# A change to a kernel

A Trainium2 kernel in raw Bass. Each change is traced through the code before it is run; then its result is given, and at the end why.

## The inputs

The reference program's inputs, by name, type and shape:

~~~text
L0_attn_hidden_states: float32 [4, 256, 512]
L0_attn_Wq: float32 [4096, 512]
L0_attn_Wk: float32 [1024, 512]
L0_attn_Wv: float32 [1024, 512]
L0_attn_Wo: float32 [512, 4096]
L0_attn_Wg: float32 [4096, 512]
L0_attn_Win: float32 [32, 512]
L0_attn_dt_bias: float32 [32]
L0_attn_A_log_bias: float32 [32]
L0_attn_gnorm_w: float32 [128]
L0_ffn_router_weight: float32 [64, 512]
L0_ffn_router_bias: float32 [64]
L0_ffn_expert_bias: float32 [64, 512]
L1_attn_in_proj_w: float32 [18560, 512]
L1_attn_conv_w: float32 [10240, 1, 4]
L1_attn_conv_b: float32 [10240]
L1_attn_dt_bias: float32 [128]
L1_attn_A_log: float32 [128]
L1_attn_D: float32 [128]
L1_attn_norm_w: float32 [8192]
L1_attn_out_proj_w: float32 [512, 8192]
L1_ffn_A: float32 [64, 16, 512]
L1_ffn_B: float32 [64, 512, 16]
L1_ffn_Wr: float32 [64, 512]
~~~

## The kernel

This version passes the check below. Parts that the changes do not touch are left out, as marked.

~~~python
from contextlib import ExitStack
import numpy as np
import concourse.bass as bass
from concourse import mybir
F32, F32R, BF16 = mybir.dt.float32, mybir.dt.float32r, mybir.dt.bfloat16
ALU = mybir.AluOpType
ACT = mybir.ActivationFunctionType
AX = mybir.AxisListType
ds = bass.ds
P = 128
NB, SEQ, HID = 4, 256, 512
TOK = NB * SEQ
NT = TOK // P
KC = HID // P
SLAB = 512
HALF = TOK // 2
EPS = 1e-5
HEAD = 32
H0, KV0, D0 = 32, 8, 128
# ... lines 20 to 44 left out
def build(nc, d, out):
    K = Core()
    with ExitStack() as ctx:
        K.sems = []
        def sem(name):
            s = ctx.enter_context(nc.semaphore(name))
            K.sems.append(s)
            return s
        def sb(name, shape, dt=F32):
            return ctx.enter_context(nc.sbuf_tensor(name, shape, dt))
        K.X = sb("X", [P, NT, HID])
        K.XTH = sb("XTH", [P, KC, TOK], F32R)
        K.XTL = sb("XTL", [P, KC, TOK], F32R)
        K.SH = [sb(f"slab_hi{i}", [P, KC, SLAB], F32R) for i in range(2)]
        K.SL = [sb(f"slab_lo{i}", [P, KC, SLAB], F32R) for i in range(2)]
        K.RAW = [sb(f"slab_raw{i}", [P, SLAB]) for i in range(KC)]
        K.ident = sb("ident", [P, P])
        K.st6 = sb("stats", [P, NT, 6])
        K.mv = sb("mean_var", [P, NT, 2])
        K.rstd = sb("rstd", [P, NT])
        K.mhalf = sb("minus_half", [P, NT])
        def bank(name):
            return ctx.enter_context(nc.psum_tensor(name, [P, SLAB], F32))
        K.PJ = [bank("proj0"), bank("proj1")]
        K.PT = bank("turned")
        K.PD = bank("decay")
        K.PY = bank("core_y")
        K.PO = bank("core_o")
        K.raw_loaded = [sem(f"raw_loaded{c}") for c in range(KC)]
        K.hi_done, K.lo_done = sem("hi_done"), sem("lo_done")
        K.unit_done = sem("unit_done")
        K.y_ready, K.turned = sem("y_ready"), sem("turned")
        K.ot_hi, K.ot_lo = sem("ot_hi"), sem("ot_lo")
        K.slab = K.unit = K.tile = 0
        S = {n: sem(n) for n in SEMS}
        K.S = S
# ... lines 81 to 86 left out
        with ExitStack() as mem:
            dt0 = mem.enter_context(nc.sbuf_tensor("dt0", [P, NT, P], F32))
# ... lines 89 to 93 left out
        with ExitStack() as mem:
            dt1 = mem.enter_context(nc.sbuf_tensor("dt1", [P, NT, P], F32))
            from_start = mem.enter_context(nc.sbuf_tensor("from_start", [P, NB, P], F32))
            to_end = mem.enter_context(nc.sbuf_tensor("to_end", [P, NB, P], F32))
            K.CW = mem.enter_context(nc.sbuf_tensor("conv_w", [P, (INTER + 2 * G1 * N1) // P, 4], F32))
            K.CB = mem.enter_context(nc.sbuf_tensor("conv_b", [P, (INTER + 2 * G1 * N1) // P], F32))
            decay_phase(nc, K, d, 1, rows[3:5], dt1, from_start, to_end, d["w_bc"][0], SLAB)
            bc_phase(nc, K, d, bc_scratch)
            mixer_phase(nc, K, d, rows[3:5], bc_scratch, dt1, from_start, to_end)
        norm_phase(nc, K, "d", d["w_r1"], True)
        with ExitStack() as mem:
            gates = mem.enter_context(nc.sbuf_tensor("adapter_gates", [P, NT, NE], F32))
# ... lines 106 to 112 stand in the diff
    + ["at_ld", "at_set", "at_rows", "at_ra", "at_rope", "at_vT", "at_v", "at_vTT", "at_xc", "at_pair", "at_e", "at_m",
       "at_mask", "at_y", "at_th", "at_gate", "at_yg", "at_sq", "at_ss", "at_p", "at_x", "at_rl"]
    + ["bc_ld", "bc_a", "bc_tap", "bc_th", "bc_cm", "bc_st0", "bc_st1", "bc_st2", "bc_st3"]
    + ["mx_ld", "mx_set", "mx_bc", "mx_row0", "mx_row1", "mx_a", "mx_tap", "mx_th", "mx_cm", "mx_hsT", "mx_pt", "mx_hs", "mx_o",
# ... lines 117 to 120 left out
def load_chunk(K, sp, n, c, src, width=SLAB):
    sp.wait_ge(K.lo_done, HEAD + KC * n + c - (KC - 1))
    sp.dma_start(K.RAW[c][:, 0:width], src).then_inc(K.raw_loaded[c], 16)
def split_hi(nc, K, act, n, par, c, last_unit, width=SLAB, scale=1.0):
    act.wait_ge(K.raw_loaded[c], HEAD + 16 * (n + 1))
    if c == 0:
        act.wait_ge(K.unit_done, HEAD + last_unit)
    if not isinstance(scale, float):
        alone(act)
    nc.scalar.activation(K.SH[par][:, c, 0:width], K.RAW[c][:, 0:width], ACT.Copy,
                         scale=scale).then_inc(K.hi_done, 1)
def split_lo(nc, K, dve, n, par, c, width=SLAB, scale=None):
    dve.wait_ge(K.hi_done, HEAD + KC * n + c + 1)
    hi = K.SH[par][:, c, 0:width].bitcast(F32)
    if scale is None:
        op = nc.vector.tensor_tensor(K.SL[par][:, c, 0:width], K.RAW[c][:, 0:width], hi, ALU.subtract)
    else:
        op = nc.vector.scalar_tensor_tensor(K.SL[par][:, c, 0:width], K.RAW[c][:, 0:width], scale, hi,
                                            ALU.mult, ALU.subtract)
    op.then_inc(K.lo_done, 1)
def unit(nc, K, pe, par, parts, wait_slab=None, wait_tile=None):
    if wait_slab is not None:
        pe.wait_ge(K.lo_done, HEAD + KC * (wait_slab + 1))
    if wait_tile is not None:
        pe.wait_ge(K.ot_lo, HEAD + wait_tile + 1)
    to = K.PJ[par] if isinstance(par, int) else par
# ... lines 147 to 166 left out
def turn_tile(nc, K, pe, m, src, free, count):
    pe.wait_ge(K.y_ready, HEAD + m + 1)
    pe.wait_ge(free, HEAD + count)
    for r in range(KC):
        tr = nc.tensor.transpose(K.PT[:, r * P:(r + 1) * P], src[:, r * P:(r + 1) * P], K.ident[:, :])
    tr.then_inc(K.turned, 1)
def tile_hi(nc, K, act, m, t, out_unit):
    act.wait_ge(K.turned, HEAD + m + 1)
    act.wait_ge(K.unit_done, HEAD + out_unit)
    nc.scalar.activation(K.OTH[t % 2][:, :, :].rearrange("p r n -> p (r n)"), K.PT[:, :], ACT.Copy).then_inc(K.ot_hi, 1)
def tile_lo(nc, K, dve, m, t):
    dve.wait_ge(K.ot_hi, HEAD + m + 1)
    return nc.vector.tensor_tensor(K.OTL[t % 2][:, :, :].rearrange("p r n -> p (r n)"), K.PT[:, :],
                                   K.OTH[t % 2][:, :, :].rearrange("p r n -> p (r n)").bitcast(F32),
                                   ALU.subtract).then_inc(K.ot_lo, 1)
def setup_phase(nc, K, d):
    S = K.S
    with nc.Block() as block:
# ... lines 185 to 196 stand in the diff
def first_loads(K, sp, n, src, width):
    for c in range(KC):
        load_chunk(K, sp, n, c, src[:, c, :], width)
def first_hi(nc, K, act, n, last_unit, width):
    for c in range(KC):
        split_hi(nc, K, act, n, n % 2, c, last_unit, width=width)
def first_lo(nc, K, dve, n, width):
    for c in range(KC):
        split_lo(nc, K, dve, n, n % 2, c, width=width)
def stream_stats(nc, K, t, sem):
    nc.vector.bn_stats(K.st6[:, t, :], K.X[:, t, :]).then_inc(sem, 1)
def norm_phase(nc, K, v, src, stats_made):
    S = K.S
    stats, aggr, rs, xn, xnT, xh, xl = (S[f"{n}_{v}"] for n in ("stats", "aggr", "rs", "xn", "xnT", "xh", "xl"))
    N, U = K.slab, K.unit
    with ExitStack() as mem:
        ve = mem.enter_context(nc.sbuf_tensor(f"var_eps_{v}", [P, NT], F32))
        XN = [mem.enter_context(nc.sbuf_tensor(f"xn{i}_{v}", [P, HID], F32)) for i in range(4)]
        banks = [K.PJ[0], K.PJ[1], K.PY, K.PO]
        block = mem.enter_context(nc.Block())
        @block.sync
        def _(sp):
            first_loads(K, sp, N, src, P)
        @block.vector
        def _(dve):
            def lo(t):
                dve.wait_ge(xh, HEAD + t + 1)
                cols = slice(t * P, (t + 1) * P)
                nc.vector.tensor_tensor(K.XTL[:, :, cols], banks[t % 4][:, :].rearrange("p (c n) -> p c n", c=KC),
# ... lines 226 to 235 stand in the diff
                nc.vector.tensor_scalar(XN[t % 4][:, :], K.X[:, t, :], K.mv[:, t, 0:1], K.rstd[:, t:t + 1],
                                        ALU.subtract, ALU.mult).then_inc(xn, 1)
                if t >= 3:
# ... lines 239 to 245 stand in the diff
            alone(pool)
            nc.gpsimd.tensor_scalar(ve[:, :], K.mv[:, :, 1], EPS, None, ALU.add).then_inc(rs, 1)
            pool.wait_ge(rs, HEAD + 1)
            alone(pool)
# ... lines 250 to 255 stand in the diff
                for c in range(KC):
                    tr = nc.tensor.transpose(banks[t % 4][:, c * P:(c + 1) * P], XN[t % 4][:, c * P:(c + 1) * P], K.ident[:, :])
                tr.then_inc(xnT, 1)
        @block.scalar
        def _(act):
            first_hi(nc, K, act, N, U, P)
            for t in range(NT):
                act.wait_ge(xnT, HEAD + t + 1)
                nc.scalar.activation(K.XTH[:, :, t * P:(t + 1) * P],
                                     banks[t % 4][:, :].rearrange("p (c n) -> p c n", c=KC), ACT.Copy).then_inc(xh, 1)
def decay_phase(nc, K, d, layer, rows, dtk, from_start, to_end, first, first_width):
    S = K.S
    ld, av, vv, tt, cc, st = (S[f"{n}_{layer}"] for n in ("dt_ld", "dt_a", "dt_v", "dt_T", "dt_c", "dt_st"))
    WIDE = TOK if layer else SEQ
    N, U = K.slab, K.unit
    with ExitStack() as mem:
        def sb(name, shape, dt=F32):
            return mem.enter_context(nc.sbuf_tensor(f"{name}_{layer}", shape, dt))
# ... lines 274 to 287 left out
        def _(sp):
            sp.dma_start(bias[:, :], d[f"dt_bias{layer}"]).then_inc(ld, 16)
            sp.dma_start(alog[:, :], d[f"a_log{layer}"]).then_inc(ld, 16)
# ... lines 291 to 304 left out
            sp.wait_ge(st, HEAD + 16 * (6 if layer else 9))
        @block.tensor
        def _(pe):
            for half in range(2):
                unit(nc, K, pe, half, channel_parts(K, N % 2, 0, half), wait_slab=N)
            use = 0
            for src, exps in ([(q, 0)] if layer == 0 else [(q, 0), (e, 1), (w, 2)]):
# ... lines 312 to 314 left out
                for i in range(2):
                    pe.wait_ge(cc, HEAD + use)
                    for t in range(WIDE // P // 2):
                        at = (WIDE // P // 2) * i + t
                        tr = nc.tensor.transpose(K.PT[:, t * P:(t + 1) * P], src[:, at * P:(at + 1) * P], K.ident[:, :])
                    tr.then_inc(tt, 1)
                    use += 1
        @block.scalar
        def _(act):
            act.wait_ge(ld, HEAD + 32)
            nc.scalar.activation(ea[:, :], alog[:, :], ACT.Exp).then_inc(av, 1)
            for b in range(2 if layer else NB):
                half = b if layer else b // 2
                act.wait_ge(K.unit_done, HEAD + U + half + 1)
                if layer:
                    nc.scalar.activation(z[:, half * HALF:(half + 1) * HALF], K.PJ[half][:, :], ACT.Identity,
                                         bias=bias[:, :]).then_inc(av, 1)
                else:
                    at = slice(b * H0, (b + 1) * H0)
                    nc.scalar.activation(z[at, :], K.PJ[half][at, (b % 2) * SEQ:(b % 2 + 1) * SEQ], ACT.Identity,
                                         bias=bias[at, :]).then_inc(av, 1)
            act.wait_ge(vv, HEAD + 1)
            nc.scalar.activation(e[:, :], dd[:, :], ACT.Exp).then_inc(av, 1)
# ... lines 338 to 343 stand in the diff
                    nc.scalar.activation(split3[k][i][:, :], ((G, R) if i == 0 else (z, dd))[k][:, :], ACT.Copy).then_inc(av, 1)
            if layer:
# ... lines 346 to 367 stand in the diff
            if layer:
                dve.wait_ge(S["bc_ld"], HEAD + 32)
                nc.vector.tensor_scalar(K.CW[:, :, :], K.CW[:, :, :], 0.5, None, ALU.mult)
# ... lines 371 to 404 left out
            first_lo(nc, K, dve, N + 1, first_width)
# ... lines 406 to 411 left out
    K.unit += 2
def attention_phase(nc, K, d, rows, dtk):
    S = K.S
# ... lines 415 to 424 stand in the diff
    pairs = [(b, p) for b in range(NB) for p in range(3)]
    PAIRS = len(pairs)
# ... lines 427 to 433 stand in the diff
        ropeB = [sb(f"ropeB{i}", [P, HALF]) for i in range(2)]
        cos, sin = sb("cos", [P, SEQ]), sb("sin", [P, SEQ])
        XC = [sb(f"xc{i}", [P, REP0, D0]) for i in range(4)]
        EX = [sb(f"ex{i}", [P, REP0, P]) for i in range(2)]
        M = [sb(f"m{i}", [P, REP0, P]) for i in range(4)]
        GT = [sb(f"gate{i}", [P, SLAB]) for i in range(GRING)]
        SQ = [sb(f"sq{i}", [P, SLAB]) for i in range(2)]
# ... lines 441 to 443 left out
        K.OTH = [sb(f"oth{i}", [P, KC, P], F32R) for i in range(2)]
        K.OTL = [sb(f"otl{i}", [P, KC, P], F32R) for i in range(2)]
        RHS = sb("g_rows", [15, NB, REP0, SEQ], BF16)
        LHS = sb("j_rows", [15, 2, TOK], BF16)
        stage = sb("stage", [15, REP0, SEQ])
        rd, nd, md = rows[0], rows[1], rows[2]
        block = mem.enter_context(nc.Block())
        def load_slab(sp, n, kind, g, c):
            if kind == 0:
                load_chunk(K, sp, n, c, d["w_kv"][ds(g, 1), :, c, :].rearrange("g p n -> (g p) n"), 256)
# ... lines 454 to 457 left out
        def _(sp):
# ... lines 459 to 463 left out
            def round_(g, last):
                n = N + 4 * g
                for c in range(KC):
                    load_slab(sp, n + 1, 1, g, c)
                sp.wait_ge(K.unit_done, HEAD + U + SLOTS * g)
                sp.dma_start(RHS[0:3, :, :, :], rd[:, :, ds(REP0 * g, REP0), :]).then_inc(S["at_rows"], 16)
                for k, src in enumerate((nd, md)):
                    sp.dma_start(LHS[3:15, k, :].rearrange("p (b t) -> p b t", b=NB),
                                 src[:, ds(12 * g, 12), :].rearrange("b r t -> r b t")).then_inc(S["at_rows"], 16)
                for j in (2, 3):
                    for c in range(KC):
                        load_slab(sp, n + j, j, g, c)
                if not last:
                    for c in range(KC):
                        load_slab(sp, n + 4, 0, g + 1, c)
            with sp.Fori(0, KV0 - 1) as g:
                round_(g, False)
            round_(KV0 - 1, True)
        @block.tensor
        def _(pe):
            def pair(g, k):
# ... lines 485 to 495 stand in the diff
                pe.wait_ge(S["at_mask"], HEAD + NT * g + t + 1)
                if t % 2:
                    pe.wait_ge(S["at_m"], HEAD + PAIRS * g + 3 * b + 2)
# ... lines 499 to 501 left out
                diag = M[(3 * b + (2 if t % 2 else 0)) % 4]
                for h in range(REP0):
                    o = K.PY[:, h * D0:(h + 1) * D0]
                    mm = nc.tensor.matmul(o, diag[:, h, :], XC[t % 4][:, h, :], start=True, stop=(t % 2 == 0))
                    if t % 2:
                        mm = nc.tensor.matmul(o, M[(3 * b + 1) % 4][:, h, :], XC[(t - 1) % 4][:, h, :], start=False, stop=True)
                mm.then_inc(S["at_y"], 1)
            def round_(g):
                n, m = N + 4 * g, T + NT * g
                for s, (kind, i) in enumerate(units):
                    if s in (4, 5):
# ... lines 513 to 517 left out
                        for t in range(4):
                            tt = 4 * (s - 4) + t
# ... lines 520 to 545 left out
                    elif kind == "q":
                        unit(nc, K, pe, s % 2, channel_parts(K, slot, i % 4, i // 4), wait_slab=w)
                    elif kind == "g":
# ... lines 549 to 551 left out
            with pe.Fori(0, KV0) as g:
                round_(g)
        def hi(act, n, g, j, c):
            u = U if (j == 0) else U + SLOTS * g + ended[j]
            split_hi(nc, K, act, n + j, (N + j) % 2, c, u, width=256 if j in (0, 4) else SLAB,
                     scale=gnorm[:, :] if j == 3 else 1.0)
        def lo(dve, n, j, c):
            split_lo(nc, K, dve, n + j, (N + j) % 2, c, width=256 if j in (0, 4) else SLAB,
                     scale=gnorm[:, :] if j == 3 else None)
        @block.scalar
        def _(act):
            act.wait_ge(S["at_ld"], HEAD + 64)
# ... lines 564 to 571 stand in the diff
                        nc.scalar.activation(V[:, 4 * (s - 4):4 * (s - 4) + 4, :].rearrange("p t n -> p (t n)"), K.PT[:, :],
                                             ACT.Copy).then_inc(S["at_v"], 1)
                    r = s - OFF
                    if r in TURN:
# ... lines 576 to 582 left out
                        nc.scalar.activation(SQ[t % 2][:, :], K.PY[:, :], ACT.Square).then_inc(S["at_sq"], 1)
                    for k in range(PAIRS):
                        if PAIR0[k] == r:
                            act.wait_ge(S["at_pair"], HEAD + PAIRS * g + k + 1)
# ... lines 587 to 595 stand in the diff
                        act.wait_ge(K.unit_done, HEAD + u + s + 1)
                        act.wait_ge(S["at_vTT"], HEAD + 2 * g)
                        nc.scalar.activation(vT[:, i * HALF:(i + 1) * HALF], K.PJ[s % 2][:, :], ACT.Copy).then_inc(S["at_vT"], 1)
                    elif kind == "g":
                        act.wait_ge(K.unit_done, HEAD + u + s + 1)
                        act.wait_ge(K.turned, HEAD + m + before(i) + 1)
                        nc.scalar.activation(GT[i % GRING][:, :], K.PJ[s % 2][:, :], ACT.Tanh, scale=0.5).then_inc(S["at_th"], 1)
            with act.Fori(0, KV0 - 1) as g:
# ... lines 604 to 606 left out
        def _(dve):
            dve.wait_ge(S["at_ld"], HEAD + 64)
            nc.vector.memset(LHS[:, :, :], 1.0)
            for b in range(NB):
                rows_set = nc.vector.tensor_copy(RHS[:, b, :, :], stage[:, :, :])
            rows_set.then_inc(S["at_set"], 1)
# ... lines 613 to 620 stand in the diff
                        tile_lo(nc, K, dve, m + t, t)
                    if r in YSLOT:
                        t = YSLOT.index(r)
                        dve.wait_ge(S["at_y"], HEAD + NT * g + t + 1)
# ... lines 625 to 628 left out
                        nc.vector.tensor_reduce(ss[t % 2][:, :], SQ[t % 2][:, :].rearrange("p (h n) -> p h n", h=REP0),
                                                AX.X, ALU.add).then_inc(S["at_ss"], 1)
                    for k in range(PAIRS):
                        if PAIR0[k] == r:
# ... lines 633 to 639 stand in the diff
                        dve.wait_ge(K.unit_done, HEAD + u + s + 1)
                        dve.wait_ge(S["at_rope"], HEAD + 10 * g + q - 1)
                        src = K.PJ[s % 2][:, :].rearrange("p (b n) -> p b n", b=2)
                        A, B = (x[q % 2][:, :].rearrange("p (b n) -> p b n", b=2) for x in (ropeA, ropeB))
                        h = D0 // 2
                        nc.vector.tensor_tensor(A, src, cos[:, :].unsqueeze(1).broadcast_to([P, 2, SEQ]), ALU.mult)
                        nc.vector.tensor_tensor(B[0:h], src[h:P], sin[h:P, :].unsqueeze(1).broadcast_to([h, 2, SEQ]), ALU.mult)
                        nc.vector.tensor_tensor(B[h:P], src[0:h], sin[0:h, :].unsqueeze(1).broadcast_to([h, 2, SEQ]),
                                                ALU.mult).then_inc(S["at_ra"], 1)
                    elif kind == "g":
# ... lines 650 to 652 left out
                    elif kind == "o":
                        dve.wait_ge(K.unit_done, HEAD + u + s + 1)
                        nc.vector.tensor_tensor(K.X[:, i, :], K.PJ[s % 2][:, :], K.X[:, i, :], ALU.add).then_inc(S["at_x"], 1)
                        if last:
                            dve.wait_ge(S["at_x"], HEAD + NT * g + i + 1)
                            stream_stats(nc, K, i, S["stats_b"])
            with dve.Fori(0, KV0 - 1) as g:
# ... lines 660 to 662 left out
        def _(pool):
            def round_(g):
                m = T + NT * g
                for s, (kind, i) in enumerate(units):
# ... lines 667 to 680 left out
                    for k in range(PAIRS):
                        if PAIR0[k] == r and pairs[k][1] != 1:
                            pool.wait_ge(S["at_m"], HEAD + PAIRS * g + k + 1)
# ... lines 684 to 687 left out
                    for t in range(NT):
                        if YSLOT[t] - 2 == r:
# ... lines 690 to 692 left out
                            nc.gpsimd.tensor_tensor(XC[t % 4][:, :, :], V[:, t:t + 1, :].broadcast_to([P, REP0, D0]),
                                                    bc(dtk[:, t, ds(REP0 * g, REP0)], [P, REP0, D0]), ALU.mult).then_inc(S["at_xc"], 1)
                    if kind == "k" or kind == "q":
# ... lines 696 to 698 left out
                        dst = kT[:, i * HALF:(i + 1) * HALF] if kind == "k" else qT[:, i % 4, (i // 4) * HALF:(i // 4 + 1) * HALF]
                        nc.gpsimd.tensor_tensor(dst, ropeA[q % 2][:, :], ropeB[q % 2][:, :], ALU.add).then_inc(S["at_rope"], 1)
            with pool.Fori(0, KV0) as g:
# ... lines 702 to 705 left out
def router_phase(nc, K, d, layer, gates):
    S = K.S
    ld, av, vv, tt, xs = (S[f"{n}_{layer}"] for n in ("rt_ld", "rt_a", "rt_v", "rt_T", "rt_x"))
    N, U = K.slab, K.unit
    with ExitStack() as mem:
        def sb(name, shape, dt=F32):
            return mem.enter_context(nc.sbuf_tensor(f"rt{layer}_{name}", shape, dt))
# ... lines 713 to 718 left out
        wT = sb("wT", [P, SLAB])
        xn = [sb(f"xn{i}", [P, HID]) for i in range(2)]
        banks = [K.PT, K.PO]
# ... lines 722 to 727 stand in the diff
                    sp.dma_start(EB[i * NE:(i + 1) * NE, :], d["expert_bias"]).then_inc(ld, 16)
        @block.tensor
        def _(pe):
            for half in range(2):
                unit(nc, K, pe, half, channel_parts(K, N % 2, 0, half), wait_slab=N)
            for i in range(2):
# ... lines 734 to 736 left out
                tr.then_inc(tt, 1)
            if layer == 0:
                pe.wait_ge(vv, HEAD + 10)
                pe.wait_ge(av, HEAD + 4)
                for t in range(4):
                    tr = nc.tensor.transpose(K.PT[:, t * P:(t + 1) * P], R2[:, 2 * t:2 * t + 2, :].rearrange("p t e -> p (t e)"), K.ident[:, :])
                tr.then_inc(tt, 1)
                pe.wait_ge(av, HEAD + 6)
                pe.wait_ge(ld, HEAD + 48)
                for t in range(NT):
                    pe.wait_ge(xs, HEAD + 3 * (t - 1))
                    rows = slice((t % 2) * NE, (t % 2 + 1) * NE)
                    nc.tensor.matmul(K.PJ[t % 2][:, :], wT[rows, (t // 2) * P:(t // 2 + 1) * P], EB[rows, :],
                                     start=True, stop=True).then_inc(tt, 1)
        @block.scalar
        def _(act):
            if layer == 0:
# ... lines 754 to 756 left out
            for half in range(2):
                act.wait_ge(K.unit_done, HEAD + U + half + 1)
                nc.scalar.activation(scT[:, half * HALF:(half + 1) * HALF], K.PJ[half][:, :], ACT.Identity,
                                     bias=bias[:, :]).then_inc(av, 1)
            for i in range(2):
# ... lines 762 to 767 stand in the diff
                act.wait_ge(tt, HEAD + 3)
                nc.scalar.activation(wT[:, :], K.PT[:, :], ACT.Copy).then_inc(av, 1)
        @block.vector
        def _(dve):
            if layer:
                nc.vector.memset(bias[:, :], 0.0).then_inc(xs, 1)
            n = 0
            def step(op):
                nonlocal n
# ... lines 777 to 782 stand in the diff
            if layer:
                op.then_inc(xs, 1)
                dve.wait_ge(xs, HEAD + 2)
# ... lines 786 to 790 left out
            if layer == 0:
                dve.wait_ge(av, HEAD + 5)
                step(nc.vector.tensor_reduce(se[:, :], E[:, :, :], AX.X, ALU.add))
# ... lines 794 to 800 left out
                step(nc.vector.tensor_reduce(ws[:, :], top[:, :, :], AX.X, ALU.add))
# ... lines 802 to 804 left out
                for t in range(NT):
# ... lines 806 to 810 left out
                    dve.wait_ge(tt, HEAD + 3 + t + 1)
# ... lines 812 to 830 left out
def conv_start(nc, act, acc, bankp, cw3, cb, inc):
    nc.scalar.activation(acc[:, :], bankp[:, :], ACT.Identity, bias=cb, scale=cw3).then_inc(inc, 1)
def conv_taps(nc, dve, acc, bankp, taps, tap, count):
    a = acc[:, :].rearrange("p (b n) -> p b n", b=2)
# ... lines 835 to 840 left out
def bc_phase(nc, K, d, scratch):
    S = K.S
    N, U = K.slab, K.unit
    with ExitStack() as mem:
        acc = [mem.enter_context(nc.sbuf_tensor(f"bc_acc{i}", [P, HALF], F32)) for i in range(4)]
        th = [mem.enter_context(nc.sbuf_tensor(f"bc_th{i}", [P, HALF], F32)) for i in range(2)]
        block = mem.enter_context(nc.Block())
        first_block = 2 * INTER // 2 // P
# ... lines 849 to 864 stand in the diff
                for j in range(2):
                    for u in range(8):
                        pe.wait_ge(S["bc_tap"], HEAD + 3 * (16 * i + 8 * j + u - 3))
                        unit(nc, K, pe, banks[u % 4], channel_parts(K, (N + j) % 2, u % 4, u // 4), wait_slab=N + 2 * i + j)
        @block.scalar
        def _(act):
            with act.Fori(0, 2) as i:
                for j in range(2):
                    for u in range(9):
                        n = 16 * i + 8 * j + u
                        blk = first_block + 8 * i + 4 * j
                        if u < KC:
                            split_hi(nc, K, act, N + 2 * i + j + 1, (N + j + 1) % 2, u, U + 16 * i + 8 * j)
                        if u < 8:
                            act.wait_ge(K.unit_done, HEAD + U + n + 1)
                            act.wait_ge(S[f"bc_st{u % 4}"], HEAD + 16 * (4 * i + 2 * j + u // 4))
                            alone(act)
                            conv_start(nc, act, acc[u % 4], banks[u % 4], K.CW[:, ds(blk + u % 4, 1), 3], K.CB[:, ds(blk + u % 4, 1)], S["bc_a"])
                        if u > 0:
                            act.wait_ge(S["bc_tap"], HEAD + 3 * n)
                            act.wait_ge(S["bc_cm"], HEAD + n - 2)
                            nc.scalar.activation(th[(u - 1) % 2][:, :], acc[(u - 1) % 4][:, :], ACT.Tanh).then_inc(S["bc_th"], 1)
        @block.vector
        def _(dve):
            with dve.Fori(0, 2) as i:
                for j in range(2):
                    for u in range(9):
# ... lines 892 to 898 left out
                        if u > 0:
                            dve.wait_ge(S["bc_th"], HEAD + n)
                            a = acc[(u - 1) % 4][:, :]
                            nc.vector.scalar_tensor_tensor(a, th[(u - 1) % 2][:, :], 1.0, a, ALU.add, ALU.mult).then_inc(S["bc_cm"], 1)
    K.slab += 4
    K.unit += 32
def mixer_phase(nc, K, d, rows, scratch, dtk, from_start, to_end):
    S = K.S
    N, U, T = K.slab, K.unit, K.tile
    SLOTS, OFF = 24, 8
    units = [("x", i) for i in range(8)] + GATE_OUT
    split = {2 * c: [(1, c)] for c in range(4)}
# ... lines 911 to 918 left out
    with ExitStack() as mem:
        def sb(name, shape, dt=F32):
            return mem.enter_context(nc.sbuf_tensor(f"mx_{name}", shape, dt))
        PD = [K.PD, mem.enter_context(nc.psum_tensor("mx_decay1", [P, SLAB], F32))]
# ... lines 923 to 928 left out
        acc = [sb(f"acc{i}", [P, HALF]) for i in range(3)]
        th = sb("th", [P, HALF])
        EX = [sb(f"ex{i}", [P, 4, P]) for i in range(2)]
        M = [sb(f"m{i}", [P, 4, P]) for i in range(4)]
# ... lines 933 to 938 left out
        K.OTH = [sb(f"oth{i}", [P, KC, P], F32R) for i in range(2)]
        K.OTL = [sb(f"otl{i}", [P, KC, P], F32R) for i in range(2)]
        RHS = [sb(f"g_rows{i}", [15, HH1, SEQ], BF16) for i in range(2)]
        LHS = [sb(f"j_rows{i}", [15, 2, SEQ], BF16) for i in range(2)]
# ... lines 943 to 950 left out
        def _(sp):
            def slab(q, j):
                w = d[("w_x", "w_gate", "w_out")[j % 3]]
                for c in range(KC):
                    load_chunk(K, sp, N + 3 * q + j, c, whole(w[ds(q + (j == 3), 1), :, c, :]))
            def row_loads(q, b):
                i = b % 2
                sp.wait_ge(S["mx_d"], HEAD + 16 * q + 4 * b - 4)
                sp.dma_start(RHS[i][0:3, :, :], G3[:, ds(HH1 * q, HH1), b * SEQ:(b + 1) * SEQ]).then_inc(S[f"mx_row{i}"], 16)
                for k in range(2):
                    sp.dma_start(LHS[i][3:15, k, :], N3[ds(3 * HH1 * q + 12 * k, 12), b * SEQ:(b + 1) * SEQ]).then_inc(S[f"mx_row{i}"], 16)
# ... lines 962 to 964 left out
            sp.dma_start(HS[0:15, 0:4, :].rearrange("p t n -> p (t n)"), d["head_rows"].rearrange("p h n -> p (h n)")).then_inc(S["mx_ld"], 16)
            def group(g, last):
                for s in range(2):
# ... lines 968 to 973 stand in the diff
                    if s == 0:
                        sp.wait_ge(S["mx_set"], HEAD + 1)
                    row_loads(q, 0)
# ... lines 977 to 980 left out
                    if not (last and s == 1):
                        slab(q, 3)
            with sp.Fori(0, G1 - 1) as g:
# ... lines 984 to 986 left out
        def _(pe):
            def product(q, s, t):
# ... lines 989 to 998 left out
                if t % 2 == 0:
                    pe.wait_ge(S["mx_xd"], HEAD + NB * q + b + 1)
                    pe.wait_ge(S["mx_to"], HEAD + NB * q + b)
                    nc.tensor.matmul(K.PO[:, :], BK[:, b, :], XD[:, :, :], start=True, stop=True).then_inc(S["mx_o"], 1)
                else:
                    pe.wait_ge(S["mx_st"], HEAD + NB * q + b + 1)
                    nc.tensor.matmul(K.PO[:, :], CT[:, t * P:(t + 1) * P], ST[:, :], start=True, stop=True).then_inc(S["mx_pof"], 1)
            def half(g, s):
                q = 2 * g + s
                n, m = N + 3 * q, T + NT * q
                for sl, (kind, i) in enumerate(units):
# ... lines 1010 to 1023 left out
                    if s == 0 and sl in (4, 6):
                        i4 = (sl - 4) // 2
                        pe.wait_ge(S["mx_bc"], HEAD + 32 * (g + 1))
                        if i4 == 0:
                            pe.wait_ge(S["mx_to"], HEAD + NB * q)
# ... lines 1029 to 1080 left out
        def _(act):
            act.wait_ge(S["mx_set"], HEAD + 1)
            def half(g, s, last):
                q = 2 * g + s
                n, u0, m = N + 3 * q, U + SLOTS * q, T + NT * q
                for sl, (kind, i) in enumerate(units):
# ... lines 1087 to 1102 left out
                    if 4 <= sl < 12:
# ... lines 1104 to 1106 left out
                        nc.scalar.activation(HS[:, 4 * (u // 4):4 * (u // 4) + 4, (u % 4) * P:(u % 4 + 1) * P],
                                             K.PT[:, :].rearrange("p (t n) -> p t n", t=4), ACT.Copy).then_inc(S["mx_hs"], 1)
                    if s == 0 and sl == 8:
                        act.wait_ge(S["mx_a"], HEAD + 3 * g + 3)
                        nc.scalar.activation(BK[:, :, :].rearrange("p b n -> p (b n)"), K.PO[:, :], ACT.Copy).then_inc(S["mx_bt"], 1)
                    if r in YSLOT and YSLOT.index(r) % 2 == 0:
                        b = YSLOT.index(r) // 2
                        act.wait_ge(S["mx_o"], HEAD + NB * q + b + 1)
                        nc.scalar.activation(ST[:, :], K.PO[:, :], ACT.Copy).then_inc(S["mx_st"], 1)
                    if r in SCORE1:
                        t = SCORE1.index(r)
                        for k in range(2):
                            act.wait_ge(S["mx_d"], HEAD + 16 * q + 2 * t + k + 1)
                            act.wait_ge(S["mx_m"], HEAD + 16 * q + 2 * t + k - 1)
                            ex = EX[k][:, :, :].rearrange("p h n -> p (h n)")
                            nc.scalar.activation(ex, PD[k][:, :], ACT.Relu, scale=-1.0).then_inc(S["mx_rl"], 1)
                            act.wait_ge(S["mx_rl"], HEAD + 16 * q + 2 * t + k + 1)
                            nc.scalar.activation(ex, ex, ACT.Exp, scale=-1.0).then_inc(S["mx_e"], 1)
# ... lines 1125 to 1132 left out
                    elif kind == "g":
                        act.wait_ge(K.unit_done, HEAD + u0 + sl + 1)
                        act.wait_ge(K.turned, HEAD + m + before(i) + 1)
                        nc.scalar.activation(GT[i % GRING][:, :], K.PJ[sl % 2][:, :], ACT.Tanh, scale=0.5).then_inc(S["mx_gth"], 1)
                    elif s == 0:
                        act.wait_ge(K.unit_done, HEAD + u0 + sl + 1)
                        act.wait_ge(S["mx_x"], HEAD + NT * g)
                        nc.scalar.activation(ACC[:, i, :], K.PJ[sl % 2][:, :], ACT.Copy).then_inc(S["mx_acc0"], 1)
                    if 1 <= sl < 9:
# ... lines 1142 to 1145 left out
                        if sl == 2:
                            act.wait_ge(S["mx_sum"], HEAD + NB * q)
                        nc.scalar.activation(TH[(sl - 1) % 2][:, :], acc[(sl - 1) % 4][:, :], ACT.Tanh).then_inc(S["mx_th"], 1)
# ... lines 1149 to 1154 left out
        def _(dve):
# ... lines 1156 to 1160 left out
            def half(g, s, last):
                q = 2 * g + s
                n, u0, m = N + 3 * q, U + SLOTS * q, T + NT * q
                for sl, (kind, i) in enumerate(units):
# ... lines 1165 to 1176 left out
                    if r in YSLOT:
# ... lines 1178 to 1182 left out
                        if t % 2:
                            dve.wait_ge(S["mx_pof"], HEAD + NB * q + b + 1)
# ... lines 1185 to 1187 left out
                            nc.vector.tensor_tensor(TO[:, :].rearrange("p (h n) -> p h n", h=HH1), K.PO[:, :].rearrange("p (h n) -> p h n", h=HH1),
                                                    bc(from_start[:, b, ds(HH1 * q, HH1)], [P, HH1, P1]), ALU.mult).then_inc(S["mx_to"], 1)
# ... lines 1190 to 1226 left out
        def _(pool):
            pool.wait_ge(S["mx_ld"], HEAD + 64)
            def half(g, s):
# ... lines 1230 to 1232 left out
                for sl in range(SLOTS):
# ... lines 1234 to 1243 left out
                    if r in YSLOT:
# ... lines 1245 to 1247 left out
                        if t % 2:
                            pool.wait_ge(S["mx_to"], HEAD + NB * q + b + 1)
                            alone(pool)
                            nc.gpsimd.tensor_tensor(HD[t % 2][:, :], HD[t % 2][:, :], TO[:, :], ALU.add).then_inc(S["mx_sum"], 1)
                            pool.wait_ge(S["mx_sum"], HEAD + NB * q + b + 1)
# ... lines 1253 to 1267 left out
                    if r in SCORE1:
# ... lines 1269 to 1274 left out
                        nc.gpsimd.tensor_tensor(XCH[t % 2][:, :, :], hs, bc(dtk[:, t, heads], [P, HH1, P1]), ALU.mult).then_inc(S["mx_xc"], 1)
                        if t % 2 == 0:
                            pool.wait_ge(S["mx_xc"], HEAD + NT * q + t + 1)
                            pool.wait_ge(S["mx_o"], HEAD + NB * q + b)
# ... lines 1279 to 1287 left out
            with pool.Fori(0, G1) as g:
# ... lines 1289 to 1293 left out
def adapter_phase(nc, K, d, gates, out):
    S = K.S
    N, U, T = K.slab, K.unit, K.tile
    SLOTS = 16
    out_slot = {t: GATE_OUT.index(("o", t)) for t in range(NT)}
    split = {c: (1, c) for c in range(4)}
    split.update({11 + c: (2, c) for c in range(4)})
    ended = {1: 0, 2: 11}
    with ExitStack() as mem:
        def sb(name, shape, dt=F32):
            return mem.enter_context(nc.sbuf_tensor(f"ad_{name}", shape, dt))
        GT = [sb(f"gate{i}", [P, SLAB]) for i in range(GRING)]
        K.OTH = [sb(f"oth{i}", [P, KC, P], F32R) for i in range(2)]
        K.OTL = [sb(f"otl{i}", [P, KC, P], F32R) for i in range(2)]
        block = mem.enter_context(nc.Block())
# ... lines 1309 to 1315 stand in the diff
                sp.wait_ge(S["ad_gate"], HEAD + NT + t + 1)
                sp.dma_start(out[t * P:(t + 1) * P, :], K.X[:, t, :]).then_inc(S["ad_st"], 16)
            sp.wait_ge(S["ad_st"], HEAD + 16 * NT)
        @block.tensor
        def _(pe):
            for h in range(2):
                n, m = N + 2 * h, T + NT * h
                for s, (kind, i) in enumerate(GATE_OUT):
# ... lines 1324 to 1332 left out
                    if kind == "g":
                        unit(nc, K, pe, s % 2, token_parts(K, N % 2, i), wait_slab=n)
                    else:
# ... lines 1336 to 1343 stand in the diff
                    if s in split and not (h == 1 and split[s][0] == 2):
                        j, c = split[s]
                        split_hi(nc, K, act, n + j, (N + j) % 2, c, u0 + ended[j])
                    if s in TURN:
                        t = TURN.index(s)
                        prev = u0 + out_slot[t - 2] + 1 if t >= 2 else u0 - SLOTS + out_slot[t + 6] + 1
# ... lines 1350 to 1357 stand in the diff
                    if s in split and not (h == 1 and split[s][0] == 2):
                        j, c = split[s]
                        split_lo(nc, K, dve, n + j, (N + j) % 2, c)
# ... lines 1361 to 1368 left out
                    else:
                        nc.vector.tensor_tensor(K.X[:, i, :], K.PJ[s % 2][:, :], K.X[:, i, :], ALU.add).then_inc(S["ad_gate"], 1)
# ... lines 1371 to 1373 left out
def slabs(w):
    n, rows = w.shape[0] // SLAB, SLAB
    return w.reshape(n, rows, KC, P).transpose(0, 3, 2, 1)
# ... lines 1377 to 1428 left out
~~~

## The check

Each version is built for the chip and then run in the instruction-level simulator with its race detector on. The run must end, and the outputs must be finite and agree with the reference within bounds. A version can fail by a data race, a semaphore race, a deadlock, NaN or inf, wrong values, a read of memory that it has not written, or a refusal by the build. The simulator fills memory that was never written with NaN and refuses most reads of bytes that still belong to an earlier tile.

## Change 1, to the kernel above

~~~diff
--- before.py
+++ after.py
@@ -106,7 +106,7 @@
             router_phase(nc, K, d, 1, gates)
             adapter_phase(nc, K, d, gates, out)
 SEMS = (
-    ["loaded"]
+    ["loaded", "loaded2"]
     + [f"{n}_{v}" for v in "abcd" for n in ("stats", "aggr", "rs", "xn", "xnT", "xh", "xl")]
     + [f"{n}_{v}" for v in "01" for n in ("dt_ld", "dt_a", "dt_v", "dt_T", "dt_c", "dt_st")]
     + [f"{n}_{v}" for v in "01" for n in ("rt_ld", "rt_a", "rt_v", "rt_T", "rt_x")]
@@ -185,12 +185,14 @@
         @block.sync
         def _(sp):
             sp.sem_inc(S["loaded"], HEAD)
-            sp.dma_start(K.X[:, :, :], d["x"].rearrange("(t p) n -> p t n", p=P)).then_inc(S["loaded"], 16)
+            sp.sem_inc(S["loaded2"], HEAD)
+            for i, sem in enumerate((S["loaded"], S["loaded2"])):
+                sp.dma_start(K.X[:, i * NT // 2:(i + 1) * NT // 2, :],
+                             d["x"][i * HALF:(i + 1) * HALF, :].rearrange("(t p) n -> p t n", p=P)).then_inc(sem, 16)
             sp.dma_start(K.ident[:, :], d["ident"]).then_inc(S["loaded"], 16)
             for s in K.sems:
-                if s is not S["loaded"]:
+                if s is not S["loaded"] and s is not S["loaded2"]:
                     sp.sem_inc(s, HEAD)
-            sp.wait_ge(S["loaded"], HEAD + 32)
         @block.vector
         def _(dve):
             nc.vector.memset(K.mhalf[:, :], -0.5)
@@ -226,10 +228,15 @@
                                         K.XTH[:, :, cols].bitcast(F32), ALU.subtract).then_inc(xl, 1)
             if not stats_made:
                 for t in range(NT):
+                    if t == 0:
+                        dve.wait_ge(S["loaded"], HEAD + 32)
+                    if t == NT // 2:
+                        dve.wait_ge(S["loaded2"], HEAD + 16)
                     stream_stats(nc, K, t, stats)
             for t in range(NT):
                 dve.wait_ge(stats, HEAD + t + 1)
                 nc.vector.bn_aggr(K.mv[:, t, :], K.st6[:, t, :]).then_inc(aggr, 1)
+            first_lo(nc, K, dve, N, P)
             dve.wait_ge(rs, HEAD + 2)
             for t in range(NT):
                 dve.wait_ge(xnT, HEAD + t - 3)
@@ -239,7 +246,6 @@
                     lo(t - 3)
             for t in range(NT - 3, NT):
                 lo(t)
-            first_lo(nc, K, dve, N, P)
         @block.gpsimd
         def _(pool):
             pool.wait_ge(aggr, HEAD + NT)
@@ -250,6 +256,8 @@
             nc.gpsimd.tensor_tensor(K.rstd[:, :], ve[:, :], K.mhalf[:, :], ALU.pow).then_inc(rs, 1)
         @block.tensor
         def _(pe):
+            if not stats_made:
+                pe.wait_ge(S["loaded"], HEAD + 32)
             for t in range(NT):
                 pe.wait_ge(xn, HEAD + t + 1)
                 pe.wait_ge(xl, HEAD + t - 3)
@@ -338,6 +346,19 @@
             act.wait_ge(vv, HEAD + 2)
             nc.scalar.activation(dd[:, :], w[:, :], ACT.Ln).then_inc(av, 1)
             first_hi(nc, K, act, N + 1, U + 2, first_width)
+            def out_of_psum(use, dst):
+                for i in range(2):
+                    act.wait_ge(tt, HEAD + 2 * use + i + 1)
+                    src = K.PT[:, :].rearrange("p (t h) -> p t h", t=4)
+                    if layer == 0:
+                        nc.scalar.activation(dst[:, i::2, 0:H0], K.PT[:, 0:P].rearrange("p (b h) -> p b h", b=NB),
+                                             ACT.Copy).then_inc(cc, 1)
+                    elif dst is dtk:
+                        nc.scalar.activation(dst[:, 4 * i:4 * i + 4, :], src, ACT.Copy).then_inc(cc, 1)
+                    else:
+                        chunk = 1 if dst is from_start else 0
+                        nc.scalar.activation(dst[:, 2 * i:2 * i + 2, :], src[:, chunk::2, :], ACT.Copy).then_inc(cc, 1)
+            out_of_psum(0, dtk)
             for i in range(3):
                 for k in range(kinds):
                     act.wait_ge(vv, HEAD + ((G_READY, R_READY)[k] if i == 0 else R_READY + kinds * (i - 1) + k + 1))
@@ -346,22 +367,9 @@
                 nc.scalar.activation(e[:, :], G[:, :], ACT.Exp).then_inc(av, 1)
                 act.wait_ge(vv, HEAD + R_READY)
                 nc.scalar.activation(w[:, :], R[:, :], ACT.Exp, scale=-1.0).then_inc(av, 1)
-            use = 0
-            for dst in ([dtk] if layer == 0 else [dtk, from_start, to_end]):
-                for i in range(2):
-                    act.wait_ge(tt, HEAD + use + 1)
-                    if layer == 0:
-                        nc.scalar.activation(dst[:, i::2, 0:H0], K.PT[:, 0:P].rearrange("p (b h) -> p b h", b=NB),
-                                             ACT.Copy).then_inc(cc, 1)
-                        use += 1
-                        continue
-                    src = K.PT[:, :].rearrange("p (t h) -> p t h", t=4)
-                    if dst is dtk:
-                        nc.scalar.activation(dst[:, 4 * i:4 * i + 4, :], src, ACT.Copy).then_inc(cc, 1)
-                    else:
-                        chunk = 1 if dst is from_start else 0
-                        nc.scalar.activation(dst[:, 2 * i:2 * i + 2, :], src[:, chunk::2, :], ACT.Copy).then_inc(cc, 1)
-                    use += 1
+            if layer:
+                out_of_psum(1, from_start)
+                out_of_psum(2, to_end)
         @block.vector
         def _(dve):
             nc.vector.memset(ones[:, :], 1.0)
@@ -415,10 +423,10 @@
     N, U, T = K.slab, K.unit, K.tile
     SLOTS, OFF = 28, 12
     units = [("k", 0), ("k", 1), ("v", 0), ("v", 1)] + [("q", i) for i in range(8)] + GATE_OUT
-    split = {s: (1, s) for s in range(4)}
-    split.update({4 + 2 * c: (2, c) for c in range(4)})
-    split.update({OFF + c: (3, c) for c in range(4)})
-    split.update({OFF + 11 + c: (4, c) for c in range(4)})
+    split = {0: [(1, 0), (1, 1)], 1: [(1, 2)], 2: [(1, 3)]}
+    split.update({4 + 2 * c: [(2, c)] for c in range(4)})
+    split.update({OFF + c: [(3, c)] for c in range(4)})
+    split.update({OFF + 11 + c: [(4, c)] for c in range(4)})
     ended = {1: 0, 2: 4, 3: 12, 4: OFF + 11}
     slab_of = {"k": 0, "v": 0, "q": 1, "g": 2, "o": 3}
     out_slot = {t: OFF + GATE_OUT.index(("o", t)) for t in range(NT)}
@@ -427,7 +435,8 @@
     with ExitStack() as mem:
         def sb(name, shape, dt=F32):
             return mem.enter_context(nc.sbuf_tensor(f"at_{name}", shape, dt))
-        PS = mem.enter_context(nc.psum_tensor("at_scores", [P, SLAB], F32))
+        PS = [K.PO, mem.enter_context(nc.psum_tensor("at_scores", [P, SLAB], F32))]
+        PD = [K.PD, mem.enter_context(nc.psum_tensor("at_decay", [P, SLAB], F32))]
         qT = sb("qT", [P, REP0, TOK])
         kT, vT, V = sb("kT", [P, TOK]), sb("vT", [P, TOK]), sb("V", [P, NT, D0])
         ropeA = [sb(f"ropeA{i}", [P, HALF]) for i in range(2)]
@@ -485,11 +494,11 @@
                 b, p = pairs[k]
                 jt, it = 2 * b + (p == 2), 2 * b + (p > 0)
                 pe.wait_ge(S["at_rope"], HEAD + 10 * g + 2 + 4 * (b // 2 + 1))
-                pe.wait_ge(S["at_m"], HEAD + PAIRS * g + k)
-                nc.tensor.matmul(PS[:, :], kT[:, jt * P:(jt + 1) * P], qT[:, :, it * P:(it + 1) * P], start=True, stop=True)
+                pe.wait_ge(S["at_m"], HEAD + PAIRS * g + k - 1)
+                nc.tensor.matmul(PS[k % 2][:, :], kT[:, jt * P:(jt + 1) * P], qT[:, :, it * P:(it + 1) * P], start=True, stop=True)
                 pe.wait_ge(S["at_rows"], HEAD + 48 * (g + 1))
-                pe.wait_ge(S["at_e"], HEAD + PAIRS * g + k)
-                nc.tensor.matmul(K.PD[:, :], LHS[:, int(p == 1), jt * P:(jt + 1) * P], RHS[:, b, :, (it % 2) * P:(it % 2 + 1) * P],
+                pe.wait_ge(S["at_e"], HEAD + PAIRS * g + k - 1)
+                nc.tensor.matmul(PD[k % 2][:, :], LHS[:, int(p == 1), jt * P:(jt + 1) * P], RHS[:, b, :, (it % 2) * P:(it % 2 + 1) * P],
                                  start=True, stop=True).then_inc(S["at_pair"], 1)
             def product(g, t):
                 b = t // 2
@@ -564,8 +573,9 @@
             def round_(g, last):
                 n, u, m = N + 4 * g, U + SLOTS * g, T + NT * g
                 for s, (kind, i) in enumerate(units):
-                    if s in split and not (last and split[s][0] == 4):
-                        hi(act, n, g, *split[s])
+                    for j, c in split.get(s, []):
+                        if not (last and j == 4):
+                            hi(act, n, g, j, c)
                     if s in (4, 5):
                         act.wait_ge(S["at_vTT"], HEAD + 2 * g + s - 3)
                         act.wait_ge(S["at_xc"], HEAD + NT * g)
@@ -587,9 +597,9 @@
                             act.wait_ge(S["at_m"], HEAD + PAIRS * g + k - 1)
                             ex = EX[k % 2][:, :, :].rearrange("p h n -> p (h n)")
                             if pairs[k][1] == 1:
-                                nc.scalar.activation(ex, K.PD[:, :], ACT.Exp).then_inc(S["at_e"], 1)
+                                nc.scalar.activation(ex, PD[k % 2][:, :], ACT.Exp).then_inc(S["at_e"], 1)
                             else:
-                                nc.scalar.activation(ex, K.PD[:, :], ACT.Relu, scale=-1.0).then_inc(S["at_rl"], 1)
+                                nc.scalar.activation(ex, PD[k % 2][:, :], ACT.Relu, scale=-1.0).then_inc(S["at_rl"], 1)
                                 act.wait_ge(S["at_rl"], HEAD + 8 * g + 2 * pairs[k][0] + (pairs[k][1] == 2) + 1)
                                 nc.scalar.activation(ex, ex, ACT.Exp, scale=-1.0).then_inc(S["at_e"], 1)
                     if kind == "v":
@@ -613,8 +623,9 @@
             def round_(g, last):
                 n, u, m = N + 4 * g, U + SLOTS * g, T + NT * g
                 for s, (kind, i) in enumerate(units):
-                    if s in split and not (last and split[s][0] == 4):
-                        lo(dve, n, *split[s])
+                    for j, c in split.get(s, []):
+                        if not (last and j == 4):
+                            lo(dve, n, j, c)
                     r = s - OFF
                     if r in TURN:
                         t = TURN.index(r)
@@ -633,7 +644,7 @@
                             dve.wait_ge(S["at_e"], HEAD + PAIRS * g + k + 1)
                             kb, kp = divmod(k - 4, 3)
                             dve.wait_ge(S["at_y"], HEAD + NT * g + 2 * kb + (kp > 0) + 1)
-                            nc.vector.tensor_tensor(M[k % 4][:, :, :].rearrange("p h n -> p (h n)"), PS[:, :],
+                            nc.vector.tensor_tensor(M[k % 4][:, :, :].rearrange("p h n -> p (h n)"), PS[k % 2][:, :],
                                                     EX[k % 2][:, :, :].rearrange("p h n -> p (h n)"), ALU.mult).then_inc(S["at_m"], 1)
                     if kind == "k" or kind == "q":
                         q = s if kind == "k" else s - 2
@@ -722,6 +733,8 @@
         block = mem.enter_context(nc.Block())
         @block.sync
         def _(sp):
+            if layer:
+                first_loads(K, sp, N + 1, d["w_ab"][0], SLAB)
             if layer == 0:
                 sp.dma_start(bias[:, :], d["router_bias"]).then_inc(ld, 16)
                 for i in range(2):
@@ -762,6 +775,8 @@
                 act.wait_ge(tt, HEAD + i + 1)
                 nc.scalar.activation(LG[:, 4 * i:4 * i + 4, :], banks[i][:, :].rearrange("p (t e) -> p t e", t=4)[:, :, 0:NE],
                                      ACT.Copy).then_inc(av, 1)
+            if layer:
+                first_hi(nc, K, act, N + 1, U + 2, SLAB)
             act.wait_ge(vv, HEAD + 2)
             nc.scalar.activation(E[:, :, :], LG[:, :, :], ACT.Exp).then_inc(av, 1)
             if layer == 0:
@@ -777,6 +792,8 @@
                 n += 1
                 op.then_inc(vv, 1)
                 dve.wait_ge(vv, HEAD + n)
+            if layer:
+                first_lo(nc, K, dve, N + 1, SLAB)
             dve.wait_ge(av, HEAD + 4)
             for t in range(NT):
                 op = nc.vector.max(top[:, t, :], LG[:, t, :])
@@ -849,16 +866,17 @@
         banks = [K.PJ[0], K.PJ[1], K.PY, K.PO]
         @block.sync
         def _(sp):
-            with sp.Fori(0, 2) as i:
-                for j in range(2):
-                    for c in range(KC):
-                        load_chunk(K, sp, N + 2 * i + j + 1, c, d["w_bc"][ds(2 * i + j + 1, 1), :, c, :].rearrange("g p n -> (g p) n"))
-                    for u in range(8):
-                        sp.wait_ge(S["bc_cm"], HEAD + 16 * i + 8 * j + u + 1)
-                        sp.dma_start(scratch[ds((2 * i + j) * SLAB + (u % 4) * P, P), (u // 4) * HALF:(u // 4 + 1) * HALF],
-                                     acc[u % 4][:, :]).then_inc(S[f"bc_st{u % 4}"], 16)
+            def load(k):
+                for c in range(KC):
+                    load_chunk(K, sp, N + k, c, d["w_bc"][k, :, c, :])
+            load(1)
             for k in range(4):
-                sp.wait_ge(S[f"bc_st{k}"], HEAD + 16 * 8)
+                for u in range(8):
+                    if u == 4 and k < 3:
+                        load(k + 2)
+                    sp.wait_ge(S["bc_cm"], HEAD + 8 * k + u + 1)
+                    sp.dma_start(scratch[k * SLAB + (u % 4) * P:k * SLAB + (u % 4 + 1) * P, (u // 4) * HALF:(u // 4 + 1) * HALF],
+                                 acc[u % 4][:, :]).then_inc(S[f"bc_st{u % 4}"], 16)
         @block.tensor
         def _(pe):
             with pe.Fori(0, 2) as i:
@@ -968,6 +986,8 @@
                     q = 2 * g + s
                     slab(q, 1)
                     if s == 0:
+                        for k in range(4):
+                            sp.wait_ge(S[f"bc_st{k}"], HEAD + 16 * 8)
                         sp.wait_ge(K.unit_done, HEAD + U + 2 * SLOTS * g)
                         sp.dma_start(BT[:, :], scratch[ds(g * P, P), :]).then_inc(S["mx_bc"], 16)
                         sp.dma_start(CT[:, :], scratch[ds(g * P + G1 * N1, P), :]).then_inc(S["mx_bc"], 16)
@@ -1309,7 +1329,7 @@
         n32 = SLAB // RANK
         @block.sync
         def _(sp):
-            for j in range(4):
+            for j in range(1, 4):
                 for c in range(KC):
                     load_chunk(K, sp, N + j, c, d["w_ab"][j, :, c, :])
             for t in range(NT):
@@ -1336,8 +1356,6 @@
                         unit(nc, K, pe, s % 2, output_parts(K, (N + 1) % 2, i), wait_slab=n + 1, wait_tile=m + i)
         @block.scalar
         def _(act):
-            for c in range(KC):
-                split_hi(nc, K, act, N, N % 2, c, U)
             for h in range(2):
                 n, u0, m = N + 2 * h, U + SLOTS * h, T + NT * h
                 for s, (kind, i) in enumerate(GATE_OUT):
@@ -1350,8 +1368,6 @@
                         tile_hi(nc, K, act, m + t, t, prev if h or t >= 2 else U)
         @block.vector
         def _(dve):
-            for c in range(KC):
-                split_lo(nc, K, dve, N, N % 2, c)
             for h in range(2):
                 n, u0, m = N + 2 * h, U + SLOTS * h, T + NT * h
                 for s, (kind, i) in enumerate(GATE_OUT):
~~~

### Trace

1. Hunks in order.
 - `SEMS` gains `loaded2`.
 - Setup: X is loaded in two halves (on `loaded` and `loaded2`) and its wait is removed.
 - `norm_phase`: DVE and PE wait for the loads; `first_lo` moves ahead of the `rs` wait.
 - `decay_phase`: `out_of_psum`; the copy of `dtk` moves ahead of the splits (`tt`, `cc`, K.PT).
 - `attention_phase`: `split` holds lists, and slab 1 is split in slots 0 to 2. PS and PD become two banks each, with waits on `at_m` and `at_e` loosened by one.
 - `router_phase`, layer 1: loads and splits slab N+1 (`w_ab[0]`).
 - `bc_phase`: the sync loop is unrolled, and the final `bc_st` waits move to the mixer's sync stream.
 - `adapter_phase`: loads start at j = 1; the first splits are removed.

2. Setup. For i = 0 and 1 the tile slices are 0:4 and 4:8; the rows are 0:512 and 512:1024, four tiles of 128. The shapes match. `loaded` receives HEAD, then 16 for X's first half and 16 for `ident`. HEAD+32 is therefore the full total, so neither DMA's partial counts can meet it early. `loaded2` ends at HEAD+16. The head loop skips both semaphores, so neither gets HEAD twice.

3. Who reads X or `ident` before those waits? In `norm_phase` DVE runs `stream_stats` for t = 0 after `loaded`, and for t = 4 after `loaded2`. The later `tensor_scalar` on X runs on DVE too, after both waits. PE reads `K.ident` after its own `pe.wait_ge(S["loaded"], HEAD + 32)`. The call lines of the first norm are left out; the other norms can only repeat waits already met.

4. `first_lo` in the norm waits on `hi_done`, which ACT raises in `first_hi` at its start, needing only sync's loads and the old units. `bn_aggr` has already raised `aggr`, so the pool can still finish `rs`. No cycle forms.

5. Decay. `out_of_psum(0, dtk)` waits `tt` at 1 and 2; use 1 waits 3 and 4; use 2 waits 5 and 6. PE gates each reuse of PT on `cc >= use`, and `cc` still rises once per copy in that order. `av` is not touched by the move, so its counts keep their order. Could ACT now stop before the splits that q needs? q is the first transposed source, while the splits are of G, R and their remainders. Lines 312-314, which hold PE's wait for q, are left out, as is most of DVE's arithmetic. The printed lines show no dependence of q on the splits.

6. Attention splits. Slot 0 takes (1,0) and (1,1), slot 1 (1,2), slot 2 (1,3); c stays ascending, so `hi_done` and `lo_done` still climb in order. Chunk 1 is loaded once chunk 1 of slab n has its low part, which was made earlier. Only c = 0 waits for the units, and that comes first. Both loops use `split.get(s, [])`, and the `last` guard still drops j = 4.

7. Attention banks. PJ0, PJ1, PT, PD, PY and PO make six; `at_scores` and `at_decay` make eight, which is 16 KiB per partition and fits.
 - Pair 0 waits HEAD-1, already met.
 - Pair 2 overwrites PS[0] after `at_m >= 1`, which is DVE's read for pair 0, and PD[0] after `at_e >= 1`, which is ACT's Exp for pair 0, after its Relu.
 - Pair 11 waits 10, which is pair 9, the same bank.
 - Round 1 pair 0 waits 11, which is pair 10, bank 0; 12 is even, so parity carries across rounds.
 
 The readers take `PS[k % 2]` and `PD[k % 2]`. EX keeps its own `at_m` wait. No printed attention line uses PO otherwise.

8. Do the looser PE waits drop an ordering for qT, kT or the rows? The RHS and LHS reloads wait `unit_done` at U + SLOTS*g, behind the previous round's pair matmuls in PE order; the Trainium skill (the TensorE page) states that MATMULs complete in program order. The pool's waits before rewriting qT (lines 696-698) are left out.

9. Router, layer 1. Loads of N+1 wait for slab N's low chunks, done in the norm. ACT's `first_hi` needs U+2, and both units were already waited for by ACT's score copies. DVE's `first_lo` comes after the bias memset, so ACT can reach `first_hi`; DVE then waits `av >= 4`, raised before it. SH[(N+1)%2] is not the buffer that the router's units read. `vv` counting does not include these instructions.

10. Adapter. With the router's slab counted once (its increment is left out), N is the slab just split. Loading j = 1..3 keeps each RAW semaphore at 16 per slab, and j = 1 finds its `lo_done` met. The removed split waits were on units that the router has already passed.

11. `bc_phase` loads. `load(1)` precedes the loop; k = 0, 1, 2 load slabs 2, 3, 4 at u = 4. `load(k+2)` needs the low chunks of N+k+1, split at u = 0..3 of step k, and stores u = 0..3 are already issued. So no cycle: slot reuse in step k needs only earlier stores. Scratch rows k*512 + (u%4)*128 equal the old ones. Each slot's semaphore gets 8 stores, or 128.

12. The removed final waits had two jobs. For the DRAM scratch, sync now waits all four `bc_st` at HEAD+128 before the BT and CT loads, the only printed readers, so that order holds. The second job is SBUF: `bc_acc` is 4 x 2 KiB, freed at the phase's end while the last stores may still be reading it. For these stores on sync, completion is known by the full semaphore count; the block's end is not evidence of it.

13. Which mixer buffers take those 8 KiB? The allocations at lines 923-928, ahead of `acc`, are left out. BT and CT are written by sync after the waits. BK and ST depend on BT's data, and are ordered after it. Early writes, such as `HS[0:15, 0:4, :]` from `head_rows`, would race if they lay there. `acc`, `th`, EX and the row buffers come after the hidden group. The printed lines neither place HS on the old bytes nor exclude it.

14. Weighing. The loads, bank ring, splits and counts all close. The riskiest new access is the mixer's early writing over `bc_acc` while its last stores drain; the moved `sp.wait_ge(S[f"bc_st{k}"], HEAD + 16 * 8)` closes it only for buffers filled from BT and CT onward. No printed line shows a collision, so the forecast is a pass, with a data race in that place as the main alternative.

Verdict before the run: it passes the check (chance of passing: 62 in 100).

### Result

The version failed with a data race.

~~~text
RaceCondition: Single-core race (core 0)
WRITE(mx_HS) without proper synchronization with prior op READ(bc_acc0) that updates bc_st0 to 160, but this WRITE only waited on bc_st0 >= 144. Both are SDMA packets (numbered per (queue, engine) ring, over the whole run, in the order their producers registered them): prior is packets on HWDGE queue of SP (qSPDynamicHW) engines 0,1,2,3,4,5,6,7,8,9,10,11,12,13,14,15 (#243 on engine 0); current is packets on HWDGE queue of SP (qSPDynamicHW) engines 0,1,2,3,4,5,6,7,8,9,10,11,12,13,14 (#250 on engine 0): the two DMAs spray these bytes over their engines differently (or the simulator does not know [cut]
Prior Instruction I-3789 :  SP DMACopy wait:S[bc_cm]>=61 out=[dt.float32@bc_scratch_set+1573376:[[1024, 128], [1, 512]]] in=[dt.float32@bc_acc0_set:[[512, 128], [1, 512]]] queue=qSPDynamicHW mode=Copy oob_is_err=True cce_op=AluOpType.bypass single_packet=False ant_dge_precooked=True  update:S[bc_st0]+=16
Current Instruction I-5100 :  SP DMACopy out=[dt.float32@mx_HS_set:[[4096, 15], [1, 2048]]] in=[dt.float32@in_head_rows_set:[[2048, 15], [1, 2048]]] queue=qSPDynamicHW mode=Copy oob_is_err=True cce_op=AluOpType.bypass single_packet=False ant_dge_precooked=True  update:S[mx_ld]+=16
~~~

## Trying a fix

Steps 12 to 14 found it. The prior store waits `bc_cm` 61 = 32 + 29, so k = 3, u = 4; it is `bc_acc0`'s eighth, lifting `bc_st0` from 144 to 160. The `mx_HS` write saw 144. The drain belongs before `bc_acc` is freed, covering every engine.

~~~diff
--- before.py
+++ after.py
@@ -878,4 +878,6 @@
                     sp.dma_start(scratch[k * SLAB + (u % 4) * P:k * SLAB + (u % 4 + 1) * P, (u // 4) * HALF:(u // 4 + 1) * HALF],
                                  acc[u % 4][:, :]).then_inc(S[f"bc_st{u % 4}"], 16)
+            for k in range(4):
+                sp.wait_ge(S[f"bc_st{k}"], HEAD + 16 * 8)
         @block.tensor
         def _(pe):
@@ -987,6 +989,4 @@
                     slab(q, 1)
                     if s == 0:
-                        for k in range(4):
-                            sp.wait_ge(S[f"bc_st{k}"], HEAD + 16 * 8)
                         sp.wait_ge(K.unit_done, HEAD + U + 2 * SLOTS * g)
                         sp.dma_start(BT[:, :], scratch[ds(g * P, P), :]).then_inc(S["mx_bc"], 16)
~~~

Each slot gets two stores per step over four steps, so every `bc_st` ends at HEAD+128 and the restored waits can be met. They stand in the block that owns `bc_acc`, before any mixer instruction, and also cover the scratch reads. The unrolled stores and early loads stay. The remaining risk is a second fault in the mixer, the last norm, the layer 1 router or the adapter, which the first race hid; their printed counts close. Chance of passing: 88 in 100.

The patched version passed the check.

The run confirms that the moved drain was the fault, and the check found no second fault behind it; the patched version was not run on a chip. The patch cures the fault. It gives up the change's later place for the `bc_st` waits, so sync issues no mixer load before the last stores have completed. Sync could also wait just ahead of the `HS` load, which would order other engines' early writes only where they wait on loads issued after that wait; this was not run. The two hunks were tested together.

## Why change 1 failed

On-chip memory that a DMA reads may be overwritten only by a write that is ordered after that read. Within one ring a later packet's write comes after an earlier packet's read, but here the bytes are spread over the engines differently, so the write has to wait for the full semaphore count. The stores out of `acc` are such reads, and ACT's slot waits in `bc_phase` stop at seven stores, because there is no ninth use that would wait for the eighth. Before the change, sync's waits at the end of its `bc_phase` stream covered the eighth in every slot, before the `ExitStack` freed the buffers.

A chip could be harmed. The store uses engines 0 to 15 and the load 0 to 14, sprayed differently. The Trainium skill, on DMA, says that nothing orders DMAs across the 16 engines, so the store could read overwritten bytes. How often is not run.

The trace in hindsight. Step 13 reached the pair and step 14 let it go. Step 13 named `HS[0:15, 0:4, :]` as an early write that would race if it lay on the old bytes, and step 14 then forecast a pass because "No printed line shows a collision". That treated an unknown address as if it were safe.

The address of `HS` is not printed, but the lifetime fault is. The diff deletes the only wait for the eighth store inside `bc_phase`, the stack closes there, and the printed `HS` load stands ahead of `def group`, where the replacement wait went. Counting ACT's slot wait to 7 of 8 would have made the gap exact. The sound forecast was a failure by a data race, since on sync the moved wait covers only what is issued after it.

The other counts rechecked here hold: `load(k + 2)` needs the low chunks of slab N+k+1, and the bank ring's waits fit its parity. The patched version's pass agrees with them.

To carry over. When a wait for a DMA that reads on-chip memory is moved past the end of the scope that owns that memory, check every write in the next scope, on any engine, that may fall on that memory and is not ordered after the DMA's read, as well as the readers of the DMA's destination.
